# Two bidirectional Mamba layers run along image rows and columns

A Trainium2 kernel in Tile, and a series of changes to it. Each change is traced through the code, then its result is given.

For each image the kernel keeps the 4096 tokens by 256 channels in SBUF and passes them through a selective-scan layer on each axis, then through four calls of a layer that mixes each 64-token line by decay-weighted scores. In `layer0`, ScalarE makes step sizes in SBUF and decays in PSUM, GpSimd makes the inflow and some of the products with C, VectorE scans and makes the rest, and TensorE projects and sums the 16 states in `ps_y`. `issue` sorts the steps of all blocks by a planned time and calls them in that order, and `pin` keeps each engine's pinned instructions in it. Tiles rotate through tagged slots in the SBUF and PSUM pools, and the dependencies on each tile give the waits between engines. In `layer0`, SBUF is almost full and the three PSUM pools fill all eight banks.

## The inputs

The reference program's inputs, by name, type and shape:

~~~text
x: float32 [2, 64, 64, 256]
L0_conv_mh_in_proj_w: float32 [1024, 256]
L0_conv_mh_conv_w: float32 [512, 4]
L0_conv_mh_conv_b: float32 [512]
L0_conv_mh_x_proj_w: float32 [48, 512]
L0_conv_mh_dt_w: float32 [512, 16]
L0_conv_mh_dt_b: float32 [512]
L0_conv_mh_A_log: float32 [512, 16]
L0_conv_mh_D: float32 [512]
L0_conv_mh_out_w: float32 [256, 512]
L0_conv_mv_in_proj_w: float32 [1024, 256]
L0_conv_mv_conv_w: float32 [512, 4]
L0_conv_mv_conv_b: float32 [512]
L0_conv_mv_x_proj_w: float32 [48, 512]
L0_conv_mv_dt_w: float32 [512, 16]
L0_conv_mv_dt_b: float32 [512]
L0_conv_mv_A_log: float32 [512, 16]
L0_conv_mv_D: float32 [512]
L0_conv_mv_out_w: float32 [256, 512]
L0_conv_fc_w: float32 [256, 1024]
L0_conv_fc_b: float32 [256]
L1_conv_t_norm_w: float32 [2, 256]
L1_conv_t_Win: float32 [2, 256, 1160]
L1_conv_t_Wconv: float32 [2, 640, 4]
L1_conv_t_bconv: float32 [2, 640]
L1_conv_t_dt_bias: float32 [2, 8]
L1_conv_t_A_log: float32 [2, 8]
L1_conv_t_D: float32 [2, 8]
L1_conv_t_gn_w: float32 [2, 512]
L1_conv_t_Wout: float32 [2, 512, 256]
L1_conv_b_norm_w: float32 [2, 256]
L1_conv_b_Win: float32 [2, 256, 1160]
L1_conv_b_Wconv: float32 [2, 640, 4]
L1_conv_b_bconv: float32 [2, 640]
L1_conv_b_dt_bias: float32 [2, 8]
L1_conv_b_A_log: float32 [2, 8]
L1_conv_b_D: float32 [2, 8]
L1_conv_b_gn_w: float32 [2, 512]
L1_conv_b_Wout: float32 [2, 512, 256]
~~~

## The kernel

This version passes the check below.

~~~python
from contextlib import ExitStack
import concourse.bass as bass
import concourse.tile as tile
from concourse import mybir
from concourse.masks import make_identity
from concourse._compat import with_exitstack
F32 = mybir.dt.float32
AF = mybir.ActivationFunctionType
ALU = mybir.AluOpType
PSUM = bass.MemoryType.PSUM
P = 128
C = 256
KT = C // P
L = 64
NTOK = L * L
DI = 512
CT = DI // P
NS0 = 16
RANK = 16
NX = RANK + 2 * NS0
TAPS = 4
NH = 8
NS1 = 64
PROJ = 2 * DI + 2 * NS1 + NH
SB = 4
TB = SB * L
NBLK = NTOK // TB
V = 2 * TB
NPAIR = SB // 2
LOG_EXP = "natural_log_exp_and_others"
G8 = 8
FAR = 1e35
UC = CT // 2
STEPS0 = (
    (-5597, "norm_x"),
    (-3575, "x_proj", 1),
    (-3363, "x_copy", 1),
    (-3214, "x_proj", 2),
    (-2936, "x_copy", 2),
    (-2787, "x_proj", 3),
    (-2695, "x_copy", 3),
    (-2588, "x_proj", 0),
    (-2348, "x_copy", 0),
    (-1836, "conv", 1, 0),
    (-1832, "conv", 3, 0),
    (-1827, "conv", 1, 1),
    (-1741, "conv_copy", 1),
    (-1476, "conv", 3, 1),
    (-1467, "conv", 0, 0),
    (-1453, "conv_copy", 3),
    (-1381, "conv", 0, 1),
    (-1374, "conv_copy", 0),
    (-1332, "conv", 2, 0),
    (-1171, "conv", 2, 1),
    (-1050, "conv_copy", 2),
    (-973, "silus"),
    (-823, "bc_proj", 0),
    (-713, "bc_proj", 1),
    (-617, "bc_spread"),
    (-609, "dt_proj", 0, 0),
    (-523, "dt_proj", 0, 1),
    (-422, "dt_softplus", 0),
    (-277, "dt_x", 0),
    (1016, "dt_proj", 1, 0),
    (1032, "dt_proj", 1, 1),
    (1078, "dt_softplus", 1),
    (1086, "skip", 0),
    (1215, "dt_x", 1),
    (1704, "gated", 0),
    (2359, "skip", 1),
    (3337, "gated", 1),
    (3630, "out_proj", 0),
    (3718, "out_proj", 1),
    (3841, "out_proj", 2),
    (3952, "out_proj", 3),
    (4168, "residual"),
)
DECAY, INFLOW, SUM = -186, -191, 170
POOL_C = ((1, 3, 5, 8, 13), (1, 3, 5, 9, 11))
POOL_OUT, POOL_SUM = 62, 133
STEPS = (
    (0, "norm_squares"),
    (30, "norm_total"),
    (106, "norm_mean"),
    (129, "norm_factor"),
    (142, "norm_scale"),
    (148, "x_proj", 0),
    (149, "dt_proj"),
    (157, "conv_start", 0),
    (176, "x_proj", 1),
    (178, "conv_start", 1),
    (179, "dt_bias"),
    (188, "bc_proj"),
    (201, "conv_taps", 0),
    (201, "bc_conv_start"),
    (205, "dt_log"),
    (217, "z_proj", 1),
    (221, "z_proj", 0),
    (223, "conv_taps", 1),
    (230, "bc_conv_taps"),
    (243, "x_silu"),
    (246, "z_silu"),
    (248, "bc_silu"),
    (251, "x_transpose", 0),
    (252, "scores"),
    (256, "dt_sum"),
    (260, "x_transpose", 1),
    (265, "x_copy", 0),
    (271, "x_copy", 1),
    (274, "decay_terms"),
    (282, "scores_twice"),
    (287, "weights", 1),
    (289, "decay_sums", 1),
    (302, "decays", 1),
    (305, "decay_sums", 0),
    (313, "weights", 0),
    (315, "decays", 0),
    (324, "mix", 1),
    (329, "mix", 0),
    (332, "outputs"),
    (356, "gated"),
    (413, "out_squares"),
    (424, "out_total"),
    (428, "out_proj"),
    (448, "out_mean"),
    (454, "out_factor"),
    (460, "out_scale"),
    (559, "residual"),
)
def seq_view(t, axis, i):
    if axis == "h":
        return t[:, :, i * TB : (i + 1) * TB].rearrange("p k (s l) -> p k s l", l=L)
    return t.rearrange("p k (h w) -> p k w h", w=L)[:, :, i * SB : (i + 1) * SB, :]
def seqs(ap):
    return ap.rearrange("p (s l) -> p s l", l=L)
def issue(blocks, period, steps):
    plan = [
        (period * i + step[0], i, n) for i in range(len(blocks)) for n, step in enumerate(steps)
    ]
    for _, i, n in sorted(plan):
        _, name, *args = steps[n]
        getattr(blocks[i], name)(*args)
class Consts:
    def __init__(self, nc, pool):
        def tile_(shape, name):
            return pool.tile(shape, F32, name=name, tag=name)
        self.ident = tile_([P, P], "ident")
        make_identity(nc, self.ident)
        self.eps_gn = tile_([P, 1], "eps_gn")
        nc.gpsimd.memset(self.eps_gn, 1e-5)
        self.eps_rms = tile_([P, 1], "eps_rms")
        nc.gpsimd.memset(self.eps_rms, 1e-6)
        self.one = tile_([P, 1], "one")
        nc.gpsimd.memset(self.one, 1.0)
        self.mean_c = tile_([P, P], "mean_c")
        nc.gpsimd.memset(self.mean_c, 1.0 / C)
        self.mean_di = tile_([P, P], "mean_di")
        nc.gpsimd.memset(self.mean_di, 1.0 / DI)
        self.gavg = tile_([P, P], "gavg")
        nc.gpsimd.memset(self.gavg, 1.0 / G8)
        for base, mult, step in ((0, 1, -G8), (G8 - 1, -1, G8)):
            nc.gpsimd.affine_select(
                out=self.gavg,
                in_=self.gavg,
                compare_op=ALU.is_ge,
                fill=0.0,
                base=base,
                pattern=[[step, P // G8], [0, G8]],
                channel_multiplier=mult,
            )
        self.between = tile_([P, L], "between")
        self.within = tile_([P, L], "within")
        for t, op, mult in ((self.between, ALU.is_gt, 1), (self.within, ALU.is_ge, -1)):
            nc.gpsimd.memset(t, 1.0)
            for half, sign in ((0, mult), (1, -mult)):
                rows = t[half * L : (half + 1) * L, :]
                nc.gpsimd.affine_select(
                    out=rows,
                    in_=rows,
                    compare_op=op,
                    fill=0.0,
                    base=0,
                    pattern=[[-sign, L]],
                    channel_multiplier=sign,
                )
        self.eye = tile_([P, L], "eye")
        self.twice = tile_([P, L], "twice")
        for q in range(2):
            rows = slice(q * L, (q + 1) * L)
            nc.vector.tensor_copy(self.eye[rows, :], self.ident[rows, rows])
        nc.vector.tensor_scalar(self.twice, self.eye, 1.0, None, ALU.add)
def group_norm(nc, k, pool, psum, src):
    n = NTOK // 512
    stats = pool.tile([P, KT, n, 6], F32, name="gn_stats")
    moments = pool.tile([P, KT, 2], F32, name="gn_moments")
    for kt in range(KT):
        for j in range(n):
            nc.vector.bn_stats(stats[:, kt, j, :], src[:, kt, j * 512 : (j + 1) * 512])
        nc.vector.bn_aggr(moments[:, kt, :], stats[:, kt, :, :].rearrange("p n s -> p (n s)"))
    mean = pool.tile([P, KT], F32, name="gn_mean")
    nc.vector.tensor_copy(mean, moments[:, :, 0])
    pm = psum.tile([P, 512], F32, name="ps_mm")
    nc.tensor.matmul(pm[:, 0:KT], lhsT=k.gavg, rhs=mean, start=True, stop=True)
    gmean = pool.tile([P, KT], F32, name="gn_gmean")
    nc.vector.tensor_copy(gmean, pm[:, 0:KT])
    spread = pool.tile([P, KT], F32, name="gn_spread")
    nc.vector.tensor_sub(spread, mean, gmean)
    nc.vector.tensor_mul(spread, spread, spread)
    nc.vector.tensor_add(spread, spread, moments[:, :, 1])
    pv = psum.tile([P, 512], F32, name="ps_mm")
    nc.tensor.matmul(pv[:, 0:KT], lhsT=k.gavg, rhs=spread, start=True, stop=True)
    std = pool.tile([P, KT], F32, name="gn_std")
    nc.scalar.activation(std, pv[:, 0:KT], AF.Sqrt, bias=k.eps_gn)
    scale = pool.tile([P, KT], F32, name="gn_scale")
    nc.vector.reciprocal(scale, std)
    shift = pool.tile([P, KT], F32, name="gn_shift")
    nc.vector.scalar_tensor_tensor(shift, gmean, -1.0, scale, ALU.mult, ALU.mult)
    return scale, shift
def layer0(tc, k, d, X, Y):
    nc = tc.nc
    with ExitStack() as ctx:
        small = ctx.enter_context(tc.tile_pool(name="l0_small", bufs=2))
        wp = ctx.enter_context(tc.tile_pool(name="l0_w", bufs=1))
        one = ctx.enter_context(tc.tile_pool(name="l0_one", bufs=1))
        two = ctx.enter_context(tc.tile_pool(name="l0_two", bufs=2))
        three = ctx.enter_context(tc.tile_pool(name="l0_three", bufs=3))
        four = ctx.enter_context(tc.tile_pool(name="l0_four", bufs=4))
        bcp = ctx.enter_context(tc.tile_pool(name="l0_bc", bufs=6))
        dram = ctx.enter_context(tc.tile_pool(name="l0_dram", bufs=3, space=bass.MemoryType.DRAM))
        ps_h = ctx.enter_context(tc.tile_pool(name="l0_ps_h", bufs=2, space=PSUM))
        ps_y = ctx.enter_context(tc.tile_pool(name="l0_ps_y", bufs=1, space=PSUM))
        ps_mm = ctx.enter_context(tc.tile_pool(name="l0_ps_mm", bufs=2, space=PSUM))
        pin = tc.keep_in_program_order
        def act(*args, **kwargs):
            pin(nc.scalar.activation(*args, **kwargs))
        def matmul(out, lhsT, rhs, start, stop):
            pin(nc.tensor.matmul(out, lhsT=lhsT, rhs=rhs, start=start, stop=stop))
        gscale, gshift = group_norm(nc, k, small, ps_mm, X)
        for axis, m, part in (("h", "mh", 2), ("v", "mv", 0)):
            w_in = wp.tile([P, KT, 2 * DI], F32, name="w_in")
            nc.sync.dma_start(out=w_in, in_=d[m + "_in_w"])
            w_x = wp.tile([P, CT, NX], F32, name="w_x")
            nc.sync.dma_start(out=w_x, in_=d[m + "_x_w"])
            w_dt = wp.tile([RANK, DI], F32, name="w_dt")
            nc.sync.dma_start(out=w_dt, in_=d[m + "_dt_w"])
            cols = wp.tile([P, CT, TAPS + 3 + NS0], F32, name="cols")
            nc.sync.dma_start(out=cols, in_=d[m + "_cols"])
            fcb = wp.tile([P, KT], F32, name="fcb")
            nc.sync.dma_start(out=fcb, in_=d["fc_b"])
            conv_w, conv_b = cols[:, :, 0:TAPS], cols[:, :, TAPS : TAPS + 1]
            dt_b, skip = cols[:, :, TAPS + 1 : TAPS + 2], cols[:, :, TAPS + 2 : TAPS + 3]
            neg_a = wp.tile([P, CT, NS0], F32, name="neg_a")
            act(neg_a, cols[:, :, TAPS + 3 :], AF.Exp)
            nc.vector.tensor_scalar(neg_a, neg_a, -1.0, -1e-30, ALU.mult, ALU.min)
            diag_w = wp.tile([P, CT, TAPS, P], F32, name="diag_w")
            diag_d = wp.tile([P, CT, P], F32, name="diag_d")
            for c in range(CT):
                for j in range(TAPS):
                    nc.gpsimd.tensor_scalar(
                        diag_w[:, c, j, :], k.ident, conv_w[:, c, j : j + 1], None, ALU.mult
                    )
                nc.gpsimd.tensor_scalar(diag_d[:, c, :], k.ident, skip[:, c, :], None, ALU.mult)
            out_w = four.tile([P, KT, DI], F32, name="prod")
            nc.sync.dma_start(out=out_w, in_=d[m + "_out_w"])
            fc_w = four.tile([P, 2, KT, C], F32, name="prod")
            nc.sync.dma_start(out=fc_w, in_=d["fc_w"][:, part : part + 2, :, :])
            w_out = wp.tile([P, CT, 2, C], F32, name="w_out")
            for c in range(CT):
                pw = ps_mm.tile([P, 512], F32, name="ps_mm")
                for j in range(2):
                    for kt in range(KT):
                        nc.tensor.matmul(
                            pw[:, j * C : (j + 1) * C],
                            lhsT=out_w[:, kt, c * P : (c + 1) * P],
                            rhs=fc_w[:, j, kt, :],
                            start=kt == 0,
                            stop=kt == KT - 1,
                        )
                act(w_out[:, c, :, :].rearrange("p j n -> p (j n)"), pw, AF.Copy)
            class Block:
                def __init__(self, i):
                    self.i = i
                    self.pp, self.pc, self.pd, self.dt, self.dtx = {}, {}, {}, {}, {}
                    self.h, self.b, self.prod, self.y, self.yg = {}, {}, {}, {}, {}
                    self.sums = [0, 0]
                def norm_x(self):
                    xs = seq_view(X, axis, self.i)
                    self.xn = one.tile([P, KT, TB], F32, name="xn")
                    for kt in range(KT):
                        pin(
                            nc.gpsimd.tensor_scalar(
                                seqs(self.xn[:, kt, :]),
                                xs[:, kt, :, :],
                                gscale[:, kt : kt + 1],
                                gshift[:, kt : kt + 1],
                                ALU.mult,
                                ALU.add,
                            )
                        )
                def x_proj(self, pair):
                    self.pp[pair] = ps_mm.tile([P, 512], F32, name="ps_mm")
                    for j in range(2):
                        mt = 2 * pair + j
                        for kt in range(KT):
                            matmul(
                                self.pp[pair][:, j * TB : (j + 1) * TB],
                                w_in[:, kt, mt * P : (mt + 1) * P],
                                self.xn[:, kt, :],
                                kt == 0,
                                kt == KT - 1,
                            )
                def x_copy(self, pair):
                    if not hasattr(self, "xi"):
                        self.xi = one.tile([P, CT, TB], F32, name="xi")
                    if pair >= CT // 2 and not hasattr(self, "gate"):
                        self.gate = two.tile([P, CT, TB], F32, name="gate")
                    dst = self.xi if pair < CT // 2 else self.gate
                    half = dst[:, 2 * (pair % 2) : 2 * (pair % 2) + 2, :]
                    act(half.rearrange("p c t -> p (c t)"), self.pp[pair], AF.Copy)
                def conv(self, c, dr):
                    if dr == 0:
                        self.pc[c] = ps_mm.tile([P, V], F32, name="ps_mm")
                    ps = self.pc[c][:, dr * TB : (dr + 1) * TB]
                    xi = self.xi[:, c, ::-1] if dr else self.xi[:, c, :]
                    matmul(ps, diag_w[:, c, TAPS - 1, :], xi, True, False)
                    for j in range(1, TAPS):
                        matmul(
                            seqs(ps)[:, :, j:],
                            diag_w[:, c, TAPS - 1 - j, :],
                            seqs(xi)[:, :, : L - j],
                            False,
                            j == TAPS - 1,
                        )
                def conv_copy(self, c):
                    if not hasattr(self, "xc"):
                        self.xc = two.tile([P, CT, V], F32, name="xc")
                    act(self.xc[:, c, :], self.pc[c], AF.Identity, bias=conv_b[:, c, :])
                def silus(self):
                    act(self.xc, self.xc, AF.Silu)
                    act(self.gate, self.gate, AF.Silu)
                    pin(nc.scalar.preload_act_table_set(LOG_EXP))
                def bc_proj(self, part):
                    if part == 0:
                        self.px = ps_mm.tile([P, V], F32, name="ps_mm")
                    for c in (2 * part, 2 * part + 1):
                        matmul(
                            self.px[:NX, :], w_x[:, c, :], self.xc[:, c, :], c == 0, c == CT - 1
                        )
                def bc_spread(self):
                    self.dbc = two.tile([NX, V], F32, name="dbc")
                    act(self.dbc, self.px[:NX, :], AF.Copy)
                    rows = dram.tile([1, 2, NS0, V], F32, name="bc_rows")
                    nc.sync.dma_start(
                        out=rows.rearrange("o k n t -> (o k n) t"), in_=self.dbc[RANK:NX, :]
                    )
                    self.spread = {}
                    for u in range(2):
                        for n in range(NS0):
                            bc = self.spread[u, n] = bcp.tile([P, 2, V], F32, name="bc")
                            nc.sync.dma_start(
                                out=bc, in_=rows[:, :, n, :].to_broadcast([P, 2, V])
                            )
                def dt_proj(self, u, j):
                    c = UC * u + j
                    self.pd[c] = ps_mm.tile([P, V], F32, name="ps_mm")
                    matmul(
                        self.pd[c], w_dt[:, c * P : (c + 1) * P], self.dbc[:RANK, :], True, True
                    )
                def dt_softplus(self, u):
                    self.dt[u] = two.tile([P, UC, V], F32, name="dt")
                    for j in range(UC):
                        c = UC * u + j
                        act(self.dt[u][:, j, :], self.pd[c], AF.Softplus, bias=dt_b[:, c, :])
                    pin(nc.scalar.preload_act_table_set(LOG_EXP))
                def dt_x(self, u):
                    self.dtx[u] = two.tile([P, UC, V], F32, name="dtx")
                    xc = self.xc[:, UC * u : UC * (u + 1), :]
                    pin(nc.gpsimd.tensor_mul(self.dtx[u], self.dt[u], xc))
                    starts = self.dt[u].rearrange("p c (s l) -> p (c s) l", l=L)[:, :, 0:1]
                    pin(nc.gpsimd.memset(starts, FAR))
                def row(self, u, what, n):
                    return self.spread[u, n][:, what : what + 1, :].to_broadcast([P, UC, V])
                def decay(self, u, n):
                    h = self.h[u, n] = ps_h.tile([P, UC, V], F32, name="ps_h")
                    for j in range(UC):
                        c = UC * u + j
                        act(h[:, j, :], self.dt[u][:, j, :], AF.Exp, scale=neg_a[:, c, n : n + 1])
                def inflow(self, u, n):
                    b = self.b[u, n] = three.tile([P, UC, V], F32, name="b")
                    pin(nc.gpsimd.tensor_mul(b, self.dtx[u], self.row(u, 0, n)))
                def scan(self, u, n):
                    h, b = self.h[u, n], self.b.pop((u, n))
                    to = h
                    if n in POOL_C[u]:
                        to = self.prod[u, n] = four.tile([P, UC, V], F32, name="prod")
                    pin(
                        nc.vector.tensor_tensor_scan(
                            *(t.rearrange("p c t -> p (c t)") for t in (to, h, b)),
                            0.0,
                            ALU.mult,
                            ALU.add,
                        )
                    )
                def times_c(self, u, n):
                    if n in POOL_C[u]:
                        prod = self.prod[u, n]
                        pin(nc.gpsimd.tensor_mul(prod, prod, self.row(u, 1, n)))
                    else:
                        prod = self.prod[u, n] = four.tile([P, UC, V], F32, name="prod")
                        pin(nc.vector.tensor_mul(prod, self.h[u, n], self.row(u, 1, n)))
                def add(self, u, n):
                    if not self.sums[u]:
                        self.y[u] = ps_y.tile([P, UC, V], F32, name="ps_y")
                    self.sums[u] += 1
                    prod = self.prod.pop((u, n))
                    for j in range(UC):
                        matmul(
                            self.y[u][:, j, :],
                            k.ident,
                            prod[:, j, :],
                            self.sums[u] == 1,
                            self.sums[u] == NS0,
                        )
                def skip(self, u):
                    for j in range(UC):
                        c = UC * u + j
                        matmul(self.y[u][:, j, :], diag_d[:, c, :], self.xc[:, c, :], False, False)
                def gated(self, u):
                    self.yg[u] = two.tile([P, UC, 2, TB], F32, name="yg")
                    gate = self.gate[:, UC * u : UC * (u + 1), :]
                    for dr in range(2):
                        y = self.y[u][:, :, dr * TB : (dr + 1) * TB]
                        pin(
                            nc.vector.tensor_mul(
                                self.yg[u][:, :, dr, :], y[:, :, ::-1] if dr else y, gate
                            )
                        )
                def out_proj(self, part):
                    if part == 0:
                        self.po = ps_mm.tile([P, 512], F32, name="ps_mm")
                    o, u = part // 2, part % 2
                    for j in range(UC):
                        for dr in range(2):
                            matmul(
                                self.po[:, o * TB : (o + 1) * TB],
                                w_out[:, UC * u + j, dr, o * P : (o + 1) * P],
                                self.yg[u][:, j, dr, :],
                                u == 0 and j == 0 and dr == 0,
                                u == 1 and j == UC - 1 and dr == 1,
                            )
                def residual(self):
                    pos = self.po.rearrange("p (o s l) -> p o s l", o=KT, l=L)
                    xs, out = seq_view(X, axis, self.i), seq_view(Y, axis, self.i)
                    for o in range(KT):
                        if axis == "h":
                            pin(
                                nc.vector.scalar_tensor_tensor(
                                    out[:, o],
                                    pos[:, o],
                                    fcb[:, o : o + 1],
                                    xs[:, o],
                                    ALU.add,
                                    ALU.add,
                                )
                            )
                        else:
                            pin(nc.vector.tensor_add(out[:, o], pos[:, o], out[:, o]))
            steps = list(STEPS0)
            for u in range(2):
                for n in range(NS0):
                    t, pool = 100 * (u * NS0 + n), n in POOL_C[u]
                    steps += [
                        (t + DECAY, "decay", u, n),
                        (t + INFLOW, "inflow", u, n),
                        (t, "scan", u, n),
                        (t + (POOL_OUT if pool else 1), "times_c", u, n),
                        (t + (POOL_SUM if pool else SUM), "add", u, n),
                    ]
            issue([Block(i) for i in range(NBLK)], 100 * 2 * NS0, steps)
def layer1(tc, k, d, U, Y, out):
    nc = tc.nc
    with ExitStack() as ctx:
        small = ctx.enter_context(tc.tile_pool(name="l1_small", bufs=2))
        wp = ctx.enter_context(tc.tile_pool(name="l1_w", bufs=2))
        one = ctx.enter_context(tc.tile_pool(name="l1_one", bufs=1))
        two = ctx.enter_context(tc.tile_pool(name="l1_two", bufs=2))
        three = ctx.enter_context(tc.tile_pool(name="l1_three", bufs=3))
        ps = ctx.enter_context(tc.tile_pool(name="l1_ps", bufs=8, space=PSUM))
        pin = tc.keep_in_program_order
        def act(*args, **kwargs):
            pin(nc.scalar.activation(*args, **kwargs))
        def matmul(out, lhsT, rhs, start, stop):
            pin(nc.tensor.matmul(out, lhsT=lhsT, rhs=rhs, start=start, stop=stop))
        gscale, gshift = group_norm(nc, k, small, ps, Y)
        for j in range(NTOK // 512):
            for kt in range(KT):
                t = slice(j * 512, (j + 1) * 512)
                nc.vector.tensor_scalar(
                    U[:, kt, t],
                    Y[:, kt, t],
                    gscale[:, kt : kt + 1],
                    gshift[:, kt : kt + 1],
                    ALU.mult,
                    ALU.add,
                )
        for call in range(4):
            ax, li = "tb"[call % 2], call // 2
            axis = "vh"[call % 2]
            w_in = wp.tile([P, KT, PROJ], F32, name="w_in")
            nc.sync.dma_start(out=w_in, in_=d[ax + "_Win"][li])
            w_out = wp.tile([P, CT, C], F32, name="w_out")
            nc.sync.dma_start(out=w_out, in_=d[ax + "_Wout"][li])
            norm_w = wp.tile([P, KT], F32, name="norm_w")
            nc.sync.dma_start(out=norm_w, in_=d[ax + "_norm_w"][li])
            cols = wp.tile([P, CT, TAPS + 3], F32, name="cols")
            nc.sync.dma_start(out=cols, in_=d[ax + "_cols"][li])
            bc_cols = wp.tile([P, TAPS + 1], F32, name="bc_cols")
            for j in range(2):
                nc.sync.dma_start(
                    out=bc_cols[j * NS1 : (j + 1) * NS1, :], in_=d[ax + "_bc_cols"][li][:, j, :]
                )
            heads = wp.tile([P, 2, NH], F32, name="heads")
            nc.sync.dma_start(out=heads, in_=d[ax + "_heads"][li : li + 1].to_broadcast([P, 2, NH]))
            skip = wp.tile([P, CT, 2], F32, name="skip")
            for e in range(2):
                nc.sync.dma_start(
                    out=skip[:, :, e : e + 1],
                    in_=d[ax + "_cols"][li][
                        e * L : e * L + 1, :, TAPS + 1 : TAPS + 2
                    ].to_broadcast([P, CT, 1]),
                )
            for kt in range(KT):
                nc.vector.tensor_scalar(
                    w_in[:, kt, :], w_in[:, kt, :], norm_w[:, kt : kt + 1], None, ALU.mult
                )
            for c in range(CT):
                nc.vector.tensor_scalar(
                    w_out[:, c, :], w_out[:, c, :], cols[:, c, TAPS + 2 : TAPS + 3], None, ALU.mult
                )
            diag_d = wp.tile([P, NH, L], F32, name="diag_d")
            nc.gpsimd.tensor_mul(
                diag_d,
                skip.rearrange("p c e -> p (c e)").unsqueeze(2).to_broadcast([P, NH, L]),
                k.eye.unsqueeze(1).to_broadcast([P, NH, L]),
            )
            neg_a = wp.tile([P, NH], F32, name="neg_a")
            pin(nc.scalar.preload_act_table_set(LOG_EXP))
            act(neg_a, heads[:, 1, :], AF.Exp)
            nc.vector.tensor_scalar(neg_a, neg_a, -1.0, None, ALU.mult)
            def project(ps, xn, col, width):
                for kt in range(KT):
                    matmul(
                        ps,
                        w_in[:, kt, col : col + width],
                        xn[:, kt, :],
                        kt == 0,
                        kt == KT - 1,
                    )
            def bank():
                return ps.tile([P, 512], F32, name="ps_mm")
            def half_of(tile_, j):
                return tile_[:, j * TB : (j + 1) * TB]
            def inv_root(dst, pm):
                act(pm, pm, AF.Ln, bias=k.eps_rms)
                act(dst, pm, AF.Exp, scale=-0.5)
            def taps(dst, pp, w):
                dsts, pps = seqs(dst), seqs(pp)
                for j in range(1, TAPS):
                    pin(
                        nc.vector.scalar_tensor_tensor(
                            dsts[:, :, j:],
                            pps[:, :, : L - j],
                            w[:, TAPS - 1 - j : TAPS - j],
                            dsts[:, :, j:],
                            ALU.mult,
                            ALU.add,
                        )
                    )
            def last_tap(dst, pp, w):
                act(dst, pp, AF.Identity, scale=w[:, TAPS - 1 : TAPS], bias=w[:, TAPS : TAPS + 1])
            class Block:
                def __init__(self, i):
                    self.i = i
                    self.us = seq_view(U, axis, i)
                def norm_squares(self):
                    self.sq = one.tile([P, KT, TB], F32, name="sq")
                    act(self.sq.rearrange("p k (s l) -> p k s l", l=L), self.us, AF.Square)
                def norm_total(self):
                    self.total = one.tile([P, TB], F32, name="total")
                    pin(nc.gpsimd.tensor_add(self.total, self.sq[:, 0, :], self.sq[:, 1, :]))
                def norm_mean(self):
                    self.pm = bank()[:, :TB]
                    matmul(self.pm, k.mean_c, self.total, True, True)
                def norm_factor(self):
                    inv_root(self.pm, self.pm)
                def norm_scale(self):
                    self.xn = three.tile([P, KT, TB], F32, name="xn")
                    pin(
                        nc.vector.tensor_mul(
                            self.xn.rearrange("p k (s l) -> p k s l", l=L),
                            self.us,
                            seqs(self.pm).unsqueeze(1).to_broadcast([P, KT, SB, L]),
                        )
                    )
                def x_proj(self, h):
                    self.px = getattr(self, "px", {})
                    self.px[h] = bank()
                    for j in range(2):
                        project(half_of(self.px[h], j), self.xn, DI + (2 * h + j) * P, P)
                def conv_start(self, h):
                    if not hasattr(self, "conv"):
                        self.conv = two.tile([P, CT, TB], F32, name="conv")
                    for j in (1, 0):
                        c = 2 * h + j
                        last_tap(self.conv[:, c, :], half_of(self.px[h], j), cols[:, c, :])
                def conv_taps(self, h):
                    for j in range(2):
                        c = 2 * h + j
                        taps(self.conv[:, c, :], half_of(self.px[h], j), cols[:, c, :])
                def bc_proj(self):
                    self.pbc = bank()[:, :TB]
                    project(self.pbc, self.xn, 2 * DI, 2 * NS1)
                def bc_conv_start(self):
                    self.conv_bc = two.tile([P, TB], F32, name="conv_bc")
                    last_tap(self.conv_bc, self.pbc, bc_cols)
                def bc_conv_taps(self):
                    taps(self.conv_bc, self.pbc, bc_cols)
                def dt_proj(self):
                    pdt = bank()
                    for q in range(NPAIR):
                        for kt in range(KT):
                            matmul(
                                pdt[:, q * NH : (q + 1) * NH],
                                self.xn[:, kt, q * P : (q + 1) * P],
                                w_in[:, kt, PROJ - NH :],
                                kt == 0,
                                kt == KT - 1,
                            )
                    self.pdt = pdt[:, : NPAIR * NH].rearrange("p (q h) -> p q h", h=NH)
                def dt_bias(self):
                    self.dt = two.tile([P, NPAIR, NH], F32, name="dt")
                    bias = heads[:, 0:1, :].to_broadcast([P, NPAIR, NH])
                    pin(nc.vector.tensor_add(self.dt, self.pdt, bias))
                def dt_log(self):
                    self.log = two.tile([P, NPAIR, NH], F32, name="log")
                    act(self.log, self.dt, AF.Abs)
                    act(self.log, self.log, AF.Exp, scale=-1.0)
                    act(self.log, self.log, AF.Ln, bias=k.one)
                def dt_sum(self):
                    dt = self.dt
                    pin(nc.vector.scalar_tensor_tensor(dt, dt, 0.0, self.log, ALU.max, ALU.add))
                    dta = two.tile([P, NPAIR, 2, NH], F32, name="dta")
                    for e in range(2):
                        rows = slice(e * L, (e + 1) * L)
                        a = neg_a[rows].unsqueeze(1).to_broadcast([L, NPAIR, NH])
                        for half in range(2):
                            to = slice(half * L, (half + 1) * L)
                            pin(nc.vector.tensor_mul(dta[to, :, e, :], dt[rows], a))
                    self.dta = dta.rearrange("p q e h -> p (q e) h")
                def z_proj(self, h):
                    self.pz = getattr(self, "pz", {})
                    self.pz[h] = bank()
                    for j in range(2):
                        project(half_of(self.pz[h], j), self.xn, (2 * h + j) * P, P)
                def x_silu(self):
                    self.xh = one.tile([P, CT, TB], F32, name="xh")
                    act(self.xh, self.conv, AF.Silu)
                def z_silu(self):
                    self.gate = two.tile([P, CT, TB], F32, name="gate")
                    for h in self.pz:
                        dst = self.gate[:, 2 * h : 2 * h + 2, :]
                        act(dst.rearrange("p c t -> p (c t)"), self.pz[h], AF.Silu)
                def bc_silu(self):
                    self.bc = two.tile([NS1, 2, TB], F32, name="bc")
                    for j in range(2):
                        act(self.bc[:, j, :], self.conv_bc[j * NS1 : (j + 1) * NS1, :], AF.Silu)
                    pin(nc.scalar.preload_act_table_set(LOG_EXP))
                def decay_terms(self):
                    self.terms = []
                    for s in range(SB):
                        terms = two.tile([P, NH, L], F32, name=f"terms{s}", tag=f"terms{s}")
                        pin(
                            nc.gpsimd.tensor_mul(
                                terms,
                                self.dta[:, s, :].unsqueeze(2).to_broadcast([P, NH, L]),
                                k.within.unsqueeze(1).to_broadcast([P, NH, L]),
                            )
                        )
                        self.terms.append(terms)
                def x_transpose(self, q):
                    self.pt = getattr(self, "pt", {})
                    self.pt[q] = bank()
                    for c in range(CT):
                        pin(
                            nc.tensor.transpose(
                                self.pt[q][:, c * P : (c + 1) * P],
                                self.xh[:, c, q * P : (q + 1) * P],
                                k.ident,
                            )
                        )
                def x_copy(self, q):
                    if not hasattr(self, "xt"):
                        self.xt = two.tile([P, NPAIR, NH, DI // NH], F32, name="xt")
                    act(self.xt[:, q].rearrange("p h e -> p (h e)"), self.pt[q], AF.Copy)
                def scores(self):
                    pg = bank()
                    for q in range(NPAIR):
                        for e in range(2):
                            t = slice(q * P + e * L, q * P + (e + 1) * L)
                            matmul(
                                pg[e * L : (e + 1) * L, q * L : (q + 1) * L],
                                self.bc[:, 0, t],
                                self.bc[:, 1, t],
                                True,
                                True,
                            )
                    self.pg = pg[:, : NPAIR * L].rearrange("p (q l) -> p q l", l=L)
                def scores_twice(self):
                    self.score = two.tile([P, NPAIR, L], F32, name="score")
                    pin(
                        nc.vector.tensor_mul(
                            self.score, self.pg, k.twice.unsqueeze(1).to_broadcast([P, NPAIR, L])
                        )
                    )
                def weights(self, q):
                    self.weight = getattr(self, "weight", {})
                    w = two.tile([P, NH, L], F32, name=f"weight{q}", tag=f"weight{q}")
                    pin(
                        nc.gpsimd.tensor_mul(
                            w,
                            self.score[:, q, :].unsqueeze(1).to_broadcast([P, NH, L]),
                            self.dt[:, q, :].unsqueeze(2).to_broadcast([P, NH, L]),
                        )
                    )
                    pin(nc.gpsimd.tensor_add(w, w, diag_d))
                    self.weight[q] = w
                def decay_sums(self, q):
                    self.seg = getattr(self, "seg", {})
                    self.seg[q] = bank()
                    for e in range(2):
                        matmul(
                            self.seg[q][e * L : (e + 1) * L],
                            k.between,
                            self.terms[2 * q + e].rearrange("p h l -> p (h l)"),
                            True,
                            True,
                        )
                def decays(self, q):
                    act(self.seg[q], self.seg[q], AF.Exp)
                def mix(self, q):
                    self.mixes = getattr(self, "mixes", {})
                    self.mixes[q] = two.tile([P, NH, L], F32, name=f"mix{q}", tag=f"mix{q}")
                    seg = self.seg[q].rearrange("p (h l) -> p h l", l=L)
                    pin(nc.vector.tensor_mul(self.mixes[q], seg, self.weight[q]))
                def outputs(self):
                    self.py = [
                        bank().rearrange("p (c q l) -> p c q l", q=NPAIR, l=L) for _ in range(2)
                    ]
                    for q in range(NPAIR):
                        for hd in range(NH):
                            for e, py in enumerate(self.py):
                                rows = slice(e * L, (e + 1) * L)
                                matmul(
                                    py[(hd % 2) * L : (hd % 2 + 1) * L, hd // 2, q, :],
                                    self.xt[rows, q, hd, :],
                                    self.mixes[q][rows, hd, :],
                                    q == 0 and hd < 2,
                                    q == NPAIR - 1 and hd >= NH - 2,
                                )
                def gated(self):
                    self.yg = two.tile([P, CT, TB], F32, name="yg")
                    yg5 = self.yg.rearrange("p c (q e l) -> p c q e l", e=2, l=L)
                    gate5 = self.gate.rearrange("p c (q e l) -> p c q e l", e=2, l=L)
                    for e, py in enumerate(self.py):
                        pin(nc.vector.tensor_mul(yg5[:, :, :, e, :], py, gate5[:, :, :, e, :]))
                def out_squares(self):
                    self.sq2 = one.tile([P, CT, TB], F32, name="sq2")
                    act(self.sq2, self.yg, AF.Square)
                def out_total(self):
                    half = one.tile([P, 2, TB], F32, name="half2")
                    pin(nc.gpsimd.tensor_add(half, self.sq2[:, 0:2, :], self.sq2[:, 2:4, :]))
                    self.total2 = two.tile([P, TB], F32, name="total2")
                    pin(nc.gpsimd.tensor_add(self.total2, half[:, 0, :], half[:, 1, :]))
                def out_proj(self):
                    self.po = bank()
                    for o in range(KT):
                        for c in range(CT):
                            matmul(
                                half_of(self.po, o),
                                w_out[:, c, o * P : (o + 1) * P],
                                self.yg[:, c, :],
                                c == 0,
                                c == CT - 1,
                            )
                def out_mean(self):
                    self.pm2 = bank()[:, :TB]
                    matmul(self.pm2, k.mean_di, self.total2, True, True)
                def out_factor(self):
                    self.rms = two.tile([P, TB], F32, name="rms")
                    inv_root(self.rms, self.pm2)
                def out_scale(self):
                    self.res = two.tile([P, KT, TB], F32, name="res")
                    pin(
                        nc.vector.tensor_mul(
                            self.res,
                            self.po.rearrange("p (o t) -> p o t", o=KT),
                            self.rms.unsqueeze(1).to_broadcast([P, KT, TB]),
                        )
                    )
                def residual(self):
                    res = self.res.rearrange("p k (s l) -> p k s l", l=L)
                    pin(nc.gpsimd.tensor_add(self.us, self.us, res))
                    if call == 3:
                        t = slice(self.i * TB, (self.i + 1) * TB)
                        pin(nc.gpsimd.tensor_add(Y[:, :, t], Y[:, :, t], U[:, :, t]))
                        nc.sync.dma_start(out=out[:, :, t], in_=Y[:, :, t])
            issue([Block(i) for i in range(NBLK)], 100, STEPS)
@with_exitstack
def mamba_layers_kernel(ctx: ExitStack, tc: tile.TileContext, d: dict, out: bass.AP):
    nc = tc.nc
    cpool = ctx.enter_context(tc.tile_pool(name="consts", bufs=1))
    big = ctx.enter_context(tc.tile_pool(name="big", bufs=1))
    k = Consts(nc, cpool)
    d0 = {n[3:]: a for n, a in d.items() if n.startswith("L0_")}
    d1 = {n[3:]: a for n, a in d.items() if n.startswith("L1_")}
    for b in range(out.shape[0]):
        X = big.tile([P, KT, NTOK], F32, name="XU")
        for j in range(NTOK // 512):
            t = slice(j * 512, (j + 1) * 512)
            nc.sync.dma_start(out=X[:, :, t], in_=d["x"][b][:, :, t])
        Y = big.tile([P, KT, NTOK], F32, name="Y")
        layer0(tc, k, d0, X, Y)
        U = big.tile([P, KT, NTOK], F32, name="XU")
        layer1(tc, k, d1, U, Y, out[b])
def _layout(inputs):
    import numpy as np
    a = {n: np.asarray(v) for n, v in inputs.items()}
    def parts(w):
        return np.moveaxis(w.reshape(-1, P, *w.shape[1:]), 0, 1)
    x = a["x"]
    n_img = x.shape[0]
    d = {"x": x.reshape(n_img, NTOK, KT, P).transpose(0, 3, 2, 1)}
    for m in ("mh", "mv"):
        w = {n[len(f"L0_conv_{m}_") :]: v for n, v in a.items() if n.startswith(f"L0_conv_{m}_")}
        d[f"L0_{m}_in_w"] = parts(w["in_proj_w"].T)
        d[f"L0_{m}_x_w"] = parts(w["x_proj_w"].T)
        d[f"L0_{m}_dt_w"] = w["dt_w"].T
        d[f"L0_{m}_out_w"] = parts(w["out_w"])
        cols = [w["conv_w"], w["conv_b"][:, None], w["dt_b"][:, None], w["D"][:, None], w["A_log"]]
        d[f"L0_{m}_cols"] = parts(np.concatenate(cols, 1))
    d["L0_fc_w"] = a["L0_conv_fc_w"].T.reshape(4, KT, P, C).transpose(2, 0, 1, 3)
    d["L0_fc_b"] = parts(a["L0_conv_fc_b"])
    for ax in "tb":
        w = {n[len("L1_conv_t_") :]: v for n, v in a.items() if n.startswith(f"L1_conv_{ax}_")}
        layers = range(w["Win"].shape[0])
        d[f"L1_{ax}_Win"] = np.stack([parts(w["Win"][i]) for i in layers])
        d[f"L1_{ax}_Wout"] = np.stack([parts(w["Wout"][i]) for i in layers])
        d[f"L1_{ax}_norm_w"] = np.stack([parts(w["norm_w"][i]) for i in layers])
        conv = np.concatenate([w["Wconv"], w["bconv"][:, :, None]], 2)
        skip = np.repeat(w["D"], DI // NH, axis=1)[:, :, None]
        cols = np.concatenate([conv[:, :DI], skip, w["gn_w"][:, :, None]], 2)
        d[f"L1_{ax}_cols"] = np.stack([parts(cols[i]) for i in layers])
        d[f"L1_{ax}_bc_cols"] = conv[:, DI:].reshape(-1, 2, NS1, TAPS + 1).transpose(0, 2, 1, 3)
        d[f"L1_{ax}_heads"] = np.stack([w["dt_bias"], w["A_log"]], 1)
    return {n: np.ascontiguousarray(v) for n, v in d.items()}
def kernel(**inputs):
    import numpy as _np
    import concourse.bacc as _bacc
    import concourse.tile as _tile
    from concourse import mybir as _mybir
    from concourse.bass_utils import run_bass_kernel_spmd as _run
    nc = _bacc.Bacc("TRN2", target_bir_lowering=False, num_devices=1)
    arrays, args = {}, {}
    for name, a in _layout(inputs).items():
        arrays[f"in_{name}_dram"] = a
        args[name] = nc.dram_tensor(
            f"in_{name}_dram", a.shape, _mybir.dt.from_np(a.dtype), kind="ExternalInput"
        ).ap()
    n_img = arrays["in_x_dram"].shape[0]
    out = nc.dram_tensor("out_dram", (n_img, P, KT, NTOK), F32, kind="ExternalOutput").ap()
    with _tile.TileContext(nc) as tc:
        mamba_layers_kernel(tc, args, out)
    r = _run(nc, [arrays], core_ids=[0])
    got = r.results[0]["out_dram"]
    return _np.ascontiguousarray(got.transpose(0, 3, 2, 1)).reshape(n_img, L, L, C)
~~~

## The check

Each version is built for the chip and then run in the instruction-level simulator with its race detector on. The run must end, and the outputs must be finite and agree with the reference within bounds. A version can fail by a data race (a PSUM bank conflict among them), a semaphore race, a deadlock, NaN or inf, wrong values, a read of memory that it has not written, or a refusal by the build. The simulator fills memory that was never written with NaN and refuses most reads of bytes that still belong to an earlier tile. Tile gives a tile its slot at its first write; tiles of one tag take their slots in the order in which the code first writes them, while other ready work may be reordered; a deadlock over slots is found when the kernel is built.

## Change 1, to the kernel above

~~~diff
--- before.py
+++ after.py
@@ -146,6 +146,17 @@
             return pool.tile(shape, F32, name=name, tag=name)
         self.ident = tile_([P, P], "ident")
         make_identity(nc, self.ident)
+        self.flip = tile_([P, P], "flip")
+        nc.gpsimd.memset(self.flip, 0.0)
+        nc.gpsimd.affine_select(
+            out=self.flip,
+            in_=self.flip,
+            compare_op=ALU.not_equal,
+            fill=1.0,
+            base=1 - P,
+            pattern=[[1, P]],
+            channel_multiplier=1,
+        )
         self.eps_gn = tile_([P, 1], "eps_gn")
         nc.gpsimd.memset(self.eps_gn, 1e-5)
         self.eps_rms = tile_([P, 1], "eps_rms")
@@ -235,6 +246,12 @@
             pin(nc.scalar.activation(*args, **kwargs))
         def matmul(out, lhsT, rhs, start, stop):
             pin(nc.tensor.matmul(out, lhsT=lhsT, rhs=rhs, start=start, stop=stop))
+        def transpose(out, x, start=True, stop=True, order=k.ident):
+            pin(
+                nc.tensor.matmul(
+                    out, lhsT=x, rhs=order, start=start, stop=stop, is_transpose=True
+                )
+            )
         gscale, gshift = group_norm(nc, k, small, ps_mm, X)
         for axis, m, part in (("h", "mh", 2), ("v", "mv", 0)):
             w_in = wp.tile([P, KT, 2 * DI], F32, name="w_in")
~~~

The change adds a `[P, P]` constant `flip`, filled by a memset and an `affine_select`, and defines a `transpose` helper in `layer0` that nothing calls. Two things are to be checked: whether the `affine_select` on `flip` reads only elements that the memset has written, and whether the `consts` pool with `flip` fits in SBUF beside `big` and all the pools of `layer0`.

`nc.gpsimd.memset(self.flip, 0.0)` writes all 128 columns of all 128 partitions. The `affine_select` on the same engine names that whole tile as `in_` and `out`, so its read depends on the memset. Its index 1 - P + p + k is zero only at k = 127 - p, where 1.0 is filled. Nothing unwritten is read.

Per partition, with each tile rounded up to 32 bytes, `consts` goes from 3,168 bytes to 3,680 with the 512 of `flip`. `big` takes 65,536, `l0_small` 1,216, `l0_w` 30,112, `l0_one` 6,144, `l0_two` 2 x 26,624 = 53,248, `l0_three` 12,288 and `l0_four` 16,384. The sum is 188,608; the `transpose` helper allocates nothing.

The Trainium skill's page "SBUF — State Buffer" leaves about 208 KiB, or 212,992 bytes, beside the descriptor scratch. No more than 24,384 remain for `l0_bc`, whose six `bc` tiles of 2 x 512 x 4 bytes need 24,576. That pool cannot be placed, so the build refuses the kernel.

Verdict: the build refuses it.

Result: the version was refused by the build.

~~~text
ValueError: Not enough space for pool "l0_bc" with 24 kb per partition, max_allocated=0 in MemoryType.SB. There was 23.65625 kb per partition left
  Pool allocated at kernel.py:239
  line 899, in kernel: mamba_layers_kernel(tc, args, out)
~~~

## Change 2, to the kernel above

~~~diff
--- before.py
+++ after.py
@@ -66,9 +66,17 @@
     (1078, "dt_softplus", 1),
     (1086, "skip", 0),
     (1215, "dt_x", 1),
-    (1704, "gated", 0),
+    (1680, "y_copy", 0),
+    (1700, "y_back", 0, 0),
+    (1705, "gated", 0, 0),
+    (1750, "y_back", 0, 1),
+    (1810, "gated", 0, 1),
     (2359, "skip", 1),
-    (3337, "gated", 1),
+    (3290, "y_copy", 1),
+    (3310, "y_back", 1, 0),
+    (3330, "gated", 1, 0),
+    (3360, "y_back", 1, 1),
+    (3437, "gated", 1, 1),
     (3630, "out_proj", 0),
     (3718, "out_proj", 1),
     (3841, "out_proj", 2),
@@ -146,6 +154,17 @@
             return pool.tile(shape, F32, name=name, tag=name)
         self.ident = tile_([P, P], "ident")
         make_identity(nc, self.ident)
+        self.flip = tile_([P, P], "flip")
+        nc.gpsimd.memset(self.flip, 0.0)
+        nc.gpsimd.affine_select(
+            out=self.flip,
+            in_=self.flip,
+            compare_op=ALU.not_equal,
+            fill=1.0,
+            base=1 - P,
+            pattern=[[1, P]],
+            channel_multiplier=1,
+        )
         self.eps_gn = tile_([P, 1], "eps_gn")
         nc.gpsimd.memset(self.eps_gn, 1e-5)
         self.eps_rms = tile_([P, 1], "eps_rms")
@@ -235,6 +254,12 @@
             pin(nc.scalar.activation(*args, **kwargs))
         def matmul(out, lhsT, rhs, start, stop):
             pin(nc.tensor.matmul(out, lhsT=lhsT, rhs=rhs, start=start, stop=stop))
+        def transpose(out, x, start=True, stop=True, order=k.ident):
+            pin(
+                nc.tensor.matmul(
+                    out, lhsT=x, rhs=order, start=start, stop=stop, is_transpose=True
+                )
+            )
         gscale, gshift = group_norm(nc, k, small, ps_mm, X)
         for axis, m, part in (("h", "mh", 2), ("v", "mv", 0)):
             w_in = wp.tile([P, KT, 2 * DI], F32, name="w_in")
@@ -347,7 +372,7 @@
                             self.px[:NX, :], w_x[:, c, :], self.xc[:, c, :], c == 0, c == CT - 1
                         )
                 def bc_spread(self):
-                    self.dbc = two.tile([NX, V], F32, name="dbc")
+                    self.dbc = one.tile([NX, V], F32, name="dbc")
                     act(self.dbc, self.px[:NX, :], AF.Copy)
                     rows = dram.tile([1, 2, NS0, V], F32, name="bc_rows")
                     nc.sync.dma_start(
@@ -410,31 +435,49 @@
                         pin(nc.vector.tensor_mul(prod, self.h[u, n], self.row(u, 1, n)))
                 def add(self, u, n):
                     if not self.sums[u]:
-                        self.y[u] = ps_y.tile([P, UC, V], F32, name="ps_y")
+                        self.y[u] = ps_y.tile([P, V // P, UC, P], F32, name="ps_y")
                     self.sums[u] += 1
                     prod = self.prod.pop((u, n))
-                    for j in range(UC):
-                        matmul(
-                            self.y[u][:, j, :],
-                            k.ident,
-                            prod[:, j, :],
-                            self.sums[u] == 1,
-                            self.sums[u] == NS0,
-                        )
+                    for v in range(V // P):
+                        for j in range(UC):
+                            transpose(
+                                self.y[u][:, v, j, :],
+                                prod[:, j, v * P : (v + 1) * P],
+                                self.sums[u] == 1 and v % 2 == 0 and j == 0,
+                                self.sums[u] == NS0 and v % 2 == 1 and j == UC - 1,
+                            )
                 def skip(self, u):
-                    for j in range(UC):
-                        c = UC * u + j
-                        matmul(self.y[u][:, j, :], diag_d[:, c, :], self.xc[:, c, :], False, False)
-                def gated(self, u):
-                    self.yg[u] = two.tile([P, UC, 2, TB], F32, name="yg")
-                    gate = self.gate[:, UC * u : UC * (u + 1), :]
+                    for v in range(V // P):
+                        for j in range(UC):
+                            c = UC * u + j
+                            matmul(
+                                self.y[u][:, v, j, :],
+                                self.xc[:, c, v * P : (v + 1) * P],
+                                diag_d[:, c, :],
+                                False,
+                                False,
+                            )
+                def y_copy(self, u):
+                    self.yt = one.tile([P, V // P, UC, P], F32, name="yt")
+                    for half in range(2):
+                        v = slice(half * (V // P // 2), (half + 1) * (V // P // 2))
+                        act(self.yt[:, v, :, :], self.y[u][:, v, :, :], AF.Copy)
+                def y_back(self, u, j):
+                    self.yb = ps_mm.tile([P, V], F32, name="ps_mm")
+                    for v in range(V // P):
+                        dst = v if v < TB // P else 3 * TB // P - 1 - v
+                        transpose(
+                            self.yb[:, dst * P : (dst + 1) * P],
+                            self.yt[:, v, j, :],
+                            order=k.ident if v < TB // P else k.flip,
+                        )
+                def gated(self, u, j):
+                    if j == 0:
+                        self.yg[u] = two.tile([P, UC, 2, TB], F32, name="yg")
+                    gate = self.gate[:, UC * u + j, :]
                     for dr in range(2):
-                        y = self.y[u][:, :, dr * TB : (dr + 1) * TB]
-                        pin(
-                            nc.vector.tensor_mul(
-                                self.yg[u][:, :, dr, :], y[:, :, ::-1] if dr else y, gate
-                            )
-                        )
+                        y = self.yb[:, dr * TB : (dr + 1) * TB]
+                        pin(nc.vector.tensor_mul(self.yg[u][:, j, dr, :], y, gate))
                 def out_proj(self, part):
                     if part == 0:
                         self.po = ps_mm.tile([P, 512], F32, name="ps_mm")
~~~

The change accumulates `ps_y` transposed, copies it to a new `yt` tile in pool `one`, transposes it back with `ident` or `flip`, and single-buffers `dbc`. Two things are to be checked: whether the start flags in `add` clear each `ps_y` bank only before its first accumulation, and whether `layer0`'s SBUF pools, with `yt`, `flip` and `dbc` as now declared, fit together.

Each (v, j) slice of `ps_y` is 128 fp32 columns, so v = 0, 1 fill one 2 KiB bank and v = 2, 3 the other. `add` sets start only for `self.sums[u] == 1 and v % 2 == 0 and j == 0`, the first write into each bank. The bank's three other slices find their bits clear and overwrite; the 15 later sums and `skip` add. Each bank is cleared once per u, before its first partial sum.

In SBUF, `yt` is 4 x 2 x 128 x 4 = 4,096 bytes per partition. `l0_one` holds `xn` 2,048, `xi` 4,096, `dbc` 2,048 and `yt` 4,096, in all 12,288. `l0_two` without `dbc` is 2 x 24,576 = 49,152. With `flip`, `consts` is 3,680; `big` is 65,536, `l0_small` 1,216, `l0_w` 30,112, `l0_three` 12,288 and `l0_four` 16,384.

These make 190,656 of about 212,992 usable bytes. At most 22,336 are left for `l0_bc`, which asks for 6 x 4,096 = 24,576. The build cannot place that pool.

Verdict: the build refuses it.

Result: the version was refused by the build.

~~~text
ValueError: Not enough space for pool "l0_bc" with 24 kb per partition, max_allocated=0 in MemoryType.SB. There was 21.65625 kb per partition left
  Pool allocated at kernel.py:247
  line 925, in kernel: mamba_layers_kernel(tc, args, out)
~~~

## Change 3, to the kernel above

~~~diff
--- before.py
+++ after.py
@@ -66,9 +66,17 @@
     (1078, "dt_softplus", 1),
     (1086, "skip", 0),
     (1215, "dt_x", 1),
-    (1704, "gated", 0),
+    (1680, "y_copy", 0),
+    (1700, "y_back", 0, 0),
+    (1705, "gated", 0, 0),
+    (1750, "y_back", 0, 1),
+    (1810, "gated", 0, 1),
     (2359, "skip", 1),
-    (3337, "gated", 1),
+    (3290, "y_copy", 1),
+    (3310, "y_back", 1, 0),
+    (3330, "gated", 1, 0),
+    (3360, "y_back", 1, 1),
+    (3437, "gated", 1, 1),
     (3630, "out_proj", 0),
     (3718, "out_proj", 1),
     (3841, "out_proj", 2),
@@ -146,6 +154,17 @@
             return pool.tile(shape, F32, name=name, tag=name)
         self.ident = tile_([P, P], "ident")
         make_identity(nc, self.ident)
+        self.flip = tile_([P, P], "flip")
+        nc.gpsimd.memset(self.flip, 0.0)
+        nc.gpsimd.affine_select(
+            out=self.flip,
+            in_=self.flip,
+            compare_op=ALU.not_equal,
+            fill=1.0,
+            base=1 - P,
+            pattern=[[1, P]],
+            channel_multiplier=1,
+        )
         self.eps_gn = tile_([P, 1], "eps_gn")
         nc.gpsimd.memset(self.eps_gn, 1e-5)
         self.eps_rms = tile_([P, 1], "eps_rms")
@@ -235,6 +254,12 @@
             pin(nc.scalar.activation(*args, **kwargs))
         def matmul(out, lhsT, rhs, start, stop):
             pin(nc.tensor.matmul(out, lhsT=lhsT, rhs=rhs, start=start, stop=stop))
+        def transpose(out, x, start=True, stop=True, order=k.ident):
+            pin(
+                nc.tensor.matmul(
+                    out, lhsT=x, rhs=order, start=start, stop=stop, is_transpose=True
+                )
+            )
         gscale, gshift = group_norm(nc, k, small, ps_mm, X)
         for axis, m, part in (("h", "mh", 2), ("v", "mv", 0)):
             w_in = wp.tile([P, KT, 2 * DI], F32, name="w_in")
@@ -347,7 +372,7 @@
                             self.px[:NX, :], w_x[:, c, :], self.xc[:, c, :], c == 0, c == CT - 1
                         )
                 def bc_spread(self):
-                    self.dbc = two.tile([NX, V], F32, name="dbc")
+                    self.dbc = one.tile([NX, V], F32, name="dbc")
                     act(self.dbc, self.px[:NX, :], AF.Copy)
                     rows = dram.tile([1, 2, NS0, V], F32, name="bc_rows")
                     nc.sync.dma_start(
@@ -410,31 +435,49 @@
                         pin(nc.vector.tensor_mul(prod, self.h[u, n], self.row(u, 1, n)))
                 def add(self, u, n):
                     if not self.sums[u]:
-                        self.y[u] = ps_y.tile([P, UC, V], F32, name="ps_y")
+                        self.y[u] = ps_y.tile([P, V // P, UC, P], F32, name="ps_y")
                     self.sums[u] += 1
                     prod = self.prod.pop((u, n))
-                    for j in range(UC):
-                        matmul(
-                            self.y[u][:, j, :],
-                            k.ident,
-                            prod[:, j, :],
-                            self.sums[u] == 1,
-                            self.sums[u] == NS0,
-                        )
+                    for v in range(V // P):
+                        for j in range(UC):
+                            transpose(
+                                self.y[u][:, v, j, :],
+                                prod[:, j, v * P : (v + 1) * P],
+                                self.sums[u] == 1 and v % 2 == 0 and j == 0,
+                                self.sums[u] == NS0 and v % 2 == 1 and j == UC - 1,
+                            )
                 def skip(self, u):
-                    for j in range(UC):
-                        c = UC * u + j
-                        matmul(self.y[u][:, j, :], diag_d[:, c, :], self.xc[:, c, :], False, False)
-                def gated(self, u):
-                    self.yg[u] = two.tile([P, UC, 2, TB], F32, name="yg")
-                    gate = self.gate[:, UC * u : UC * (u + 1), :]
+                    for v in range(V // P):
+                        for j in range(UC):
+                            c = UC * u + j
+                            matmul(
+                                self.y[u][:, v, j, :],
+                                self.xc[:, c, v * P : (v + 1) * P],
+                                diag_d[:, c, :],
+                                False,
+                                False,
+                            )
+                def y_copy(self, u):
+                    self.yt = four.tile([P, V // P, UC, P], F32, name="prod")
+                    for half in range(2):
+                        v = slice(half * (V // P // 2), (half + 1) * (V // P // 2))
+                        act(self.yt[:, v, :, :], self.y[u][:, v, :, :], AF.Copy)
+                def y_back(self, u, j):
+                    self.yb = ps_mm.tile([P, V], F32, name="ps_mm")
+                    for v in range(V // P):
+                        dst = v if v < TB // P else 3 * TB // P - 1 - v
+                        transpose(
+                            self.yb[:, dst * P : (dst + 1) * P],
+                            self.yt[:, v, j, :],
+                            order=k.ident if v < TB // P else k.flip,
+                        )
+                def gated(self, u, j):
+                    if j == 0:
+                        self.yg[u] = two.tile([P, UC, 2, TB], F32, name="yg")
+                    gate = self.gate[:, UC * u + j, :]
                     for dr in range(2):
-                        y = self.y[u][:, :, dr * TB : (dr + 1) * TB]
-                        pin(
-                            nc.vector.tensor_mul(
-                                self.yg[u][:, :, dr, :], y[:, :, ::-1] if dr else y, gate
-                            )
-                        )
+                        y = self.yb[:, dr * TB : (dr + 1) * TB]
+                        pin(nc.vector.tensor_mul(self.yg[u][:, j, dr, :], y, gate))
                 def out_proj(self, part):
                     if part == 0:
                         self.po = ps_mm.tile([P, 512], F32, name="ps_mm")
~~~

The change accumulates `ps_y` transposed, copies it into a `yt` tile under tag `prod`, transposes it back with `ident` or `flip`, and single-buffers `dbc`. Two things are to be checked: whether the start flags in `add` preserve every partial sum sharing a `ps_y` bank, and whether `yt` can take and release a `prod` slot without a cycle of waits among scans, sums and `y_back`.

A (v, j) slice of `ps_y` is 128 fp32 columns, so v = 0, 1 share one 2 KiB bank and v = 2, 3 the other. Start is set only for `self.sums[u] == 1 and v % 2 == 0 and j == 0`, the first write in each bank. By the Trainium skill's page "PSUM — Partial Sum Buffer" it clears the bank's bits; the other three slices then overwrite and set theirs, as an fp32 transpose does. Later sums and `skip` (step 1086, after the first sum at 170) add, so every partial sum survives.

`prod` has four slots. Around step 1680 its tiles come as (0,13), (0,14), (0,15), (1,0), `yt`; (0,13) is summed at 1433. The next four, at 1700, 1801, 1900 and 2001, need tiles last read at 1570, 1670, 1750 and 1770. Around 3290, steps 3300, 3401, 3500 and 3601 need 3170, 3270, 3360 and 3370. The two `ps_mm` slots serve `y_back` too: tiles taken at 1700, 1733, 1750, 3310 and 3360 need ones last read by 1459, 1705, 1747, 3037 and 3330. `ps_y`, taken again at 1770 and 3370, is copied at 1680 and 3290. Every one of these waits points to an earlier call, so no cycle closes. The SBUF pools total 211,136 of about 212,992 bytes.

Verdict: it passes the check.

Result: the version passed the check.

## Change 4, on top of change 3

~~~diff
--- before.py
+++ after.py
@@ -285,9 +285,9 @@
                         diag_w[:, c, j, :], k.ident, conv_w[:, c, j : j + 1], None, ALU.mult
                     )
                 nc.gpsimd.tensor_scalar(diag_d[:, c, :], k.ident, skip[:, c, :], None, ALU.mult)
-            out_w = four.tile([P, KT, DI], F32, name="prod")
+            out_w = three.tile([P, KT, DI], F32, name="b")
             nc.sync.dma_start(out=out_w, in_=d[m + "_out_w"])
-            fc_w = four.tile([P, 2, KT, C], F32, name="prod")
+            fc_w = three.tile([P, 2, KT, C], F32, name="b")
             nc.sync.dma_start(out=fc_w, in_=d["fc_w"][:, part : part + 2, :, :])
             w_out = wp.tile([P, CT, 2, C], F32, name="w_out")
             for c in range(CT):
@@ -307,6 +307,7 @@
                     self.i = i
                     self.pp, self.pc, self.pd, self.dt, self.dtx = {}, {}, {}, {}, {}
                     self.h, self.b, self.prod, self.y, self.yg = {}, {}, {}, {}, {}
+                    self.pt, self.scaled, self.yb = {}, {}, {}
                     self.sums = [0, 0]
                 def norm_x(self):
                     xs = seq_view(X, axis, self.i)
~~~

The change loads `out_w` and `fc_w` into tag `b` of pool `three` instead of tag `prod`, and initialises `pt`, `scaled` and `yb` as dictionaries in `Block`. Two things are to be checked: whether the `b` slots pass between the weight loads and the `inflow` tiles without overlap or deadlock on both axes, and whether `self.yb` is a PSUM tile whenever `gated` slices it.

`out_w`, `fc_w` and `b` are each 4,096 bytes per partition, and tag `b` has three slots. On axis "h" the two loads take two of them; their only readers are the 16 matmuls into `pw`, which are called before any block step and need nothing from one. The first `inflow` takes the third slot, and the next two follow `out_w` and `fc_w`. After that, `inflow` stands at t - 191 and `scan` at t, so the tile three later is written at t + 109, after the scan that frees its slot. On axis "v" the loads follow the last block's tiles (1,13) and (1,14), and the first `inflow` follows (1,15). Their scans need no "v" load, so all waits point backward and no circle forms.

`__init__` binds `self.yb` to an empty dictionary, and `y_back` rebinds it to a `ps_mm` tile. The calls come as 1700 and 1705, 1750 and 1810, 3310 and 3330, 3360 and 3437, with `y_back` first in each pair. `gated` therefore always slices the tile of its own u and j.

Verdict: it passes the check.

Result: the version passed the check.
